# A change to a kernel

A Trainium2 kernel in raw Bass. Each change is traced through the code before it is run; then its result is given, and at the end why.

## The inputs

From the reference program:

~~~python
kernel_name = 'mk_seq_preln_d1_jaxref_r8_9956cf'
_drawn_inputs = setup_inputs
def setup_inputs(seed: int=0):
    np.random.seed(seed)
    _w = jnp.asarray
    def _L0_attn_setup():
        import jax, jax.numpy as jnp
        import numpy as np
        NUM_HEADS = 16
        EPS = 1e-06
        def _split_heads(t, h):
            b, s, d = t.shape
            return t.reshape(b, s, h, d // h).transpose(0, 2, 1, 3)
        key = jax.random.key(seed)
        ks = jax.random.split(key, 6)
        b, s, d = (4, 512, 128)
        scale = 1.0 / np.sqrt(d)
        return {'x': jax.random.normal(ks[0], (b, s, d), dtype=jnp.float32), 'wq': jax.random.normal(ks[1], (d, d), dtype=jnp.float32) * scale, 'wk': jax.random.normal(ks[2], (d, d), dtype=jnp.float32) * scale, 'wv': jax.random.normal(ks[3], (d, d), dtype=jnp.float32) * scale, 'wo': jax.random.normal(ks[4], (d, d), dtype=jnp.float32) * scale, 'bo': jnp.zeros((d,), dtype=jnp.float32)}
    _L0_attn_in = _L0_attn_setup()
    def _L0_ffn_setup():
        import jax, jax.numpy as jnp
        import numpy as np
        D_MODEL = 128
        N_EXPERTS = 16
        TOP_K = 2
        EXPERT_DIM = 128
        SHARED_DIM = 256
        B, T = (2, 128)
        key = jax.random.key(seed)
        ks = jax.random.split(key, 7)
        std = 0.02
        return {'x': jax.random.normal(ks[0], (B, T, D_MODEL), dtype=jnp.float32), 'router_w': jax.random.normal(ks[1], (N_EXPERTS, D_MODEL), dtype=jnp.float32) * std, 'gate_up_w': jax.random.normal(ks[2], (N_EXPERTS, D_MODEL, 2 * EXPERT_DIM), dtype=jnp.float32) * std, 'down_w': jax.random.normal(ks[3], (N_EXPERTS, EXPERT_DIM, D_MODEL), dtype=jnp.float32) * std, 'shared_gate_w': jax.random.normal(ks[4], (SHARED_DIM, D_MODEL), dtype=jnp.float32) * std, 'shared_up_w': jax.random.normal(ks[5], (SHARED_DIM, D_MODEL), dtype=jnp.float32) * std, 'shared_down_w': jax.random.normal(ks[6], (D_MODEL, SHARED_DIM), dtype=jnp.float32) * std}
    _L0_ffn_in = _L0_ffn_setup()
    _d = {'L0_attn_x': _L0_attn_in['x'], 'L0_attn_wq': _L0_attn_in['wq'], 'L0_attn_wk': _L0_attn_in['wk'], 'L0_attn_wv': _L0_attn_in['wv'], 'L0_attn_wo': _L0_attn_in['wo'], 'L0_attn_bo': _L0_attn_in['bo'], 'L0_ffn_router_w': _L0_ffn_in['router_w'], 'L0_ffn_gate_up_w': _L0_ffn_in['gate_up_w'], 'L0_ffn_down_w': _L0_ffn_in['down_w'], 'L0_ffn_shared_gate_w': _L0_ffn_in['shared_gate_w'], 'L0_ffn_shared_up_w': _L0_ffn_in['shared_up_w'], 'L0_ffn_shared_down_w': _L0_ffn_in['shared_down_w']}
    _x0 = _d['L0_attn_x']
    _d['L0_attn_x'] = jax.random.normal(jax.random.fold_in(jax.random.key(seed), 1), (16, 256, 128), dtype=_x0.dtype)
    del _x0
    return _d
def setup_inputs(seed=0):
    import zlib
    import numpy as np
    out = dict(_drawn_inputs(seed))
    spreads = {'L0_attn_bo': (0.0, 0.1)}
    factors = {'L0_attn_wq': 3.425,
     'L0_ffn_router_w': 8.0,
     'L0_ffn_gate_up_w': 8.0,
     'L0_ffn_down_w': 8.0,
     'L0_ffn_shared_gate_w': 6.899,
     'L0_ffn_shared_up_w': 6.837,
     'L0_ffn_shared_down_w': 6.81}
    for name, (base, spread) in spreads.items():
        noise = np.random.default_rng([zlib.crc32(name.encode()), seed]).standard_normal(out[name].shape)
        drawn = base * np.exp(spread * noise) if base else spread * noise
        out[name] = jnp.asarray(drawn.astype(out[name].dtype))
    for name, factor in factors.items():
        out[name] = (out[name] * factor).astype(out[name].dtype)
    return out
~~~

## The kernel

This version passes the check below. Parts that the changes do not touch are left out, as marked.

~~~python
import concourse.bass as bass
from concourse import mybir
from contextlib import ExitStack
P = 128
D = 128
HEADS = 16
HD = D // HEADS
BATCHES, SEQ = 16, 256
TOKENS = BATCHES * SEQ
EXPERTS, TOP_K = 16, 2
EXP_DIM = 128
SHARED = 256
LN_EPS, ATT_EPS = 1e-5, 1e-6
QUAD = 4
QTOK = QUAD * P
NQ = TOKENS // QTOK
SPQ = QTOK // SEQ
RK = D + HEADS
REGION = TOKENS + P
ROW = D + 2
PAIRS = TOP_K * TOKENS
BLOCKS = PAIRS // P
MAX_ITEMS = BLOCKS + EXPERTS - 1
BODY = 16
TURNS = -(-MAX_ITEMS // BODY)
ITEMS = TURNS * BODY
HALF = 2 * P
HALVES = TOKENS // HALF
AHEAD = 9
WLEAD, YLEAD = 4, 5
SPAN = 144
DONE_FIRST = 16
DUE = {3: (0,), 2: (1,), 1: (2, 3)}
PARTS = 3
PAD_ROWS = 8
YROW = D + 2
T_ROW, T_EXP, T_Y = 0, 1, 2
LAST = [b for b in range(BLOCKS) if b < 4 or b >= BLOCKS - 4 or b % 2 == 1]
C_IDENT, C_TRI, C_MASK = 0, P, 2 * P
C_IOTA = C_MASK + RK
C_BASE = C_IOTA + EXPERTS
C_SLOT = C_BASE + EXPERTS
C_CUM = C_SLOT + 1
C_STRICT = C_CUM + EXPERTS
C_ONE = C_STRICT + EXPERTS
C_BLOCK = C_ONE + EXPERTS
C_ALL = C_BLOCK + BLOCKS
W_Q, W_KV, W_O, W_R = 0, D, 3 * D, 4 * D
W_ALL = 4 * D + EXPERTS
F_EXP = 2 * EXP_DIM + D
F_SG = EXPERTS * F_EXP
F_SU = F_SG + SHARED
F_SD = F_SU + SHARED
F_ALL = F_SD + SHARED // P * D
def preln_block(nc, x, w_att, bo, w_ffn, consts, tokid, out):
    assert BODY % 2 == 0 and P == D == EXP_DIM and BLOCKS % PAD_ROWS == 0
    F32, BF16 = mybir.dt.float32, mybir.dt.bfloat16
    U32, I32 = mybir.dt.uint32, mybir.dt.int32
    ALU, ACT, AX = mybir.AluOpType, mybir.ActivationFunctionType, mybir.AxisListType
    x_v = x.rearrange("(q b p j) c -> q p b (j c)", b=SPQ, p=P, j=2)
    out_v = out.rearrange("(q b p j) c -> q p b (j c)", b=SPQ, p=P, j=2)
    with ExitStack() as ctx:
        def sb(name, shape, dt=F32):
            return ctx.enter_context(nc.sbuf_tensor(name, shape, dt))
        def pb(name, shape):
            return ctx.enter_context(nc.psum_tensor(name, shape, F32))
        def sem(name):
            return ctx.enter_context(nc.semaphore(name))
        routed = nc.dram_tensor("routed", ((EXPERTS + 1) * REGION, ROW), F32, kind="Internal").ap()
        results = nc.dram_tensor("results", (PAIRS, D), F32, kind="Internal").ap()
        res_v = results.rearrange("(q b p j k) c -> q p b (j k c)", b=SPQ, p=P, j=2, k=TOP_K)
        X = sb("X", [P, NQ * QTOK])
        X1 = sb("X1", [P, NQ * QTOK])
        ZT = sb("ZT", [P, NQ * QTOK])
        WA = sb("WA", [P, W_ALL])
        WF = sb("WF", [P, F_ALL])
        CN = sb("CN", [P, C_ALL])
        TOK = sb("TOK", [P, NQ * QUAD * TOP_K], U32)
# ... lines 79 to 83 left out
        ones = sb("ones", [P, P], BF16)
# ... lines 85 to 90 left out
        ZB = sb("ZB", [P, NQ * QUAD * TOP_K * ROW])
        Z = ZB[:, :].rearrange("p (q t k r) -> p q t k r", q=NQ, t=QUAD, k=TOP_K)
        YL = ZB[:, 0:NQ * TOP_K * QTOK].rearrange("p (q f) -> p q f", q=NQ)
        y_of = ZB[:, 0:NQ * TOP_K * QTOK].rearrange("p (q t k c) -> p q t k c", q=NQ, t=QUAD, k=TOP_K)
        XN = sb("XN", [P, 2, QUAD, D])
        XNT = sb("XNT", [P, 2, QTOK])
# ... lines 97 to 100 left out
        QF = sb("QF", [P, 2, QTOK])
        KF = sb("KF", [P, 2, QUAD, D])
        V = sb("V", [P, 2, QUAD, RK])
        KV = sb("KV", [P, SPQ, RK])
        den = sb("den", [P, QUAD, HEADS])
        rden = sb("rden", [P, QUAD, HEADS])
        att = sb("att", [P, QUAD, D])
        attT = sb("attT", [P, QTOK])
        c_stat = sb("c_stat", [P, QUAD, 6])
        c_mv = sb("c_mv", [P, QUAD, 2])
        c_rs = sb("c_rs", [P, 6, QUAD])
        top = sb("top", [P, QUAD, 8])
        top_i = sb("top_i", [P, QUAD, 8], U32)
        onehot = sb("onehot", [P, QUAD, TOP_K, EXPERTS])
        chosen = sb("chosen", [P, QUAD, EXPERTS], BF16)
        chosen_all = sb("chosen_all", [P, QUAD, EXPERTS], BF16)
        slot = sb("slot", [P, QUAD, EXPERTS])
        slot_k = sb("slot_k", [P, QUAD, TOP_K, EXPERTS])
        ROWS = sb("ROWS", [P, NQ, QUAD, TOP_K], U32)
        gate_e = sb("gate_e", [P, QUAD, TOP_K])
        gate_1 = sb("gate_1", [P, QUAD, TOP_K])
        pad = sb("pad", [P, PAD_ROWS, ROW])
        pad_at = sb("pad_at", [1, EXPERTS], I32)
        cnt_e = sb("cnt_e", [EXPERTS, P])
        ends_a = sb("ends_a", [EXPERTS, 2, P], I32)
        ends_b = sb("ends_b", [EXPERTS, 2, P], I32)
        top_b = sb("top_b", [EXPERTS, P])
        split = sb("split", [EXPERTS, P])
        before = sb("before", [P, EXPERTS])
        before_v = sb("before_v", [P, 2, EXPERTS])
        item = sb("item", [P, 3])
        item_b = sb("item_b", [P, 1])
        item_r = sb("item_r", [P, 2])
        within = sb("within", [P, len(LAST)], BF16)
        table_f = sb("table_f", [P, 3])
        table = sb("table", [1, 3, SPAN], I32)
        done = sb("done", [1, len(LAST)], I32)
        XS = sb("XS", [P, BODY, ROW])
        Y = sb("Y", [P, (BLOCKS + 1) * YROW])
        xhT = attT[:, :].rearrange("p (b a c) -> p b a c", b=2, a=2)
        sg, h = att[:, 0:2, :], att[:, 2:4, :]
        sh_s = [rq[:, :], rk[:, :, :].rearrange("p t c -> p (t c)")]
# ... lines 143 to 148 left out
        pZ = pb("pZ", [P, 512])
# ... lines 150 to 161 left out
        def banks_of(i):
            return early[i % 3] if i < AHEAD else late[i % 2]
        def down_bank(i):
            if AHEAD - 3 <= i < AHEAD:
                return early[i % 3][0 if i % 3 == 0 else 1][:, 0:2 * D]
            return banks_of(i)[0][:, 0:2 * D] if i == HALVES - 1 else pSD
# ... lines 168 to 170 left out
        s_ones, s_tri, s_bo, s_parts = sem("s_ones"), sem("s_tri"), sem("s_bo"), sem("s_parts")
        a_stats, a_aggr, a_rstd, a_norm = sem("a_stats"), sem("a_aggr"), sem("a_rstd"), sem("a_norm")
        a_ln, a_y, a_n1, a_n2 = sem("a_ln"), sem("a_y"), sem("a_n1"), sem("a_n2")
        a_shift = sem("a_shift")
        c_ln, c_y, c_n1, c_n2 = sem("c_ln"), sem("c_y"), sem("c_n1"), sem("c_n2")
        a_T, a_xT, a_q, a_kv = sem("a_T"), sem("a_xT"), sem("a_q"), sem("a_kv")
        a_rk, a_ek, a_rq, a_eq, a_v = sem("a_rk"), sem("a_ek"), sem("a_rq"), sem("a_eq"), sem("a_v")
        a_kf, a_qf = sem("a_kf"), sem("a_qf")
        b_kv, b_mask, b_num = sem("b_kv"), sem("b_mask"), sem("b_num")
        b_den, b_rden, b_att = sem("b_den"), sem("b_rden"), sem("b_att")
        b_T, b_aT, b_wo = sem("b_T"), sem("b_aT"), sem("b_wo")
        c_x1, c_stats, c_aggr, c_rstd = sem("c_x1"), sem("c_stats"), sem("c_aggr"), sem("c_rstd")
        c_shift, c_za = sem("c_shift"), sem("c_za")
        c_z, c_zdup, c_T, c_zT = sem("c_z"), sem("c_zdup"), sem("c_T"), sem("c_zT")
        c_lg, c_top, c_idx = sem("c_lg"), sem("c_top"), sem("c_idx")
        c_oh, c_ch, c_rank, c_cha = sem("c_oh"), sem("c_ch"), sem("c_rank"), sem("c_cha")
        c_slot, c_slotk, c_rows = sem("c_slot"), sem("c_slotk"), sem("c_rows")
        c_ge, c_g1, c_pay = sem("c_ge"), sem("c_g1"), sem("c_pay")
        scat = [sem("scat0"), sem("scat1"), sem("scat2")]
        t_cnt, t_cnts, t_end, t_int, t_shift, t_split = (sem("t_cnt"), sem("t_cnts"), sem("t_end"), sem("t_int"),
                                                         sem("t_shift"), sem("t_split"))
        t_cum, t_v, t_tab, t_row, t_table = sem("t_cum"), sem("t_v"), sem("t_tab"), sem("t_row"), sem("t_table")
        t_pad, t_still, t_pads, t_zero = sem("t_pad"), sem("t_still"), sem("t_pads"), sem("t_zero")
        xs = [sem(f"xs{j}") for j in range(BODY)]
        ysc = [sem(f"ysc{j}") for j in range(4)]
        s_T, s_xhT, s_gu, s_silu, s_h = sem("s_T"), sem("s_xhT"), sem("s_gu"), sem("s_silu"), sem("s_h")
        s_D, s_y, s_acc = sem("s_D"), sem("s_y"), sem("s_acc")
        h_gu, h_silu, h_h, h_d, h_add = sem("h_gu"), sem("h_silu"), sem("h_h"), sem("h_d"), sem("h_add")
        yl = [sem(f"yl{q}") for q in range(NQ)]
        c_sum, c_out, s_out = sem("c_sum"), sem("c_out"), sem("s_out")
        def wait(eng, semaphore, count):
            if not isinstance(count, int) or count > 0:
                eng.wait_ge(semaphore, count)
        def quad(t, q):
            return t[:, bass.ds(q * QTOK, QTOK)]
        def tiles(q):
            return range(q * QUAD, (q + 1) * QUAD)
        def wait_apart(eng, semaphore, count):
            eng.wait_ge(semaphore, count)
            eng.sem_inc(waited, 1)
        def has(s, lag):
            return 0 <= s - lag < NQ
        def values(eng, row, most):
            return nc.values_load_multi_w_load_instructions(
                row, engines=(eng.engine,), min_val=0, max_val=most,
                skip_runtime_bounds_check_because="the table is clamped where it is made")[1]
        block = ctx.enter_context(nc.Block())
        @block.sync
        def _(sp):
            for q in range(NQ):
                sp.dma_start(quad(X, q).rearrange("p (b f) -> p b f", b=SPQ), x_v[q]).then_inc(s_x[q], 16)
                if q == 2:
                    sp.dma_start(bo_row[:, :], bo.to_broadcast([PARTS, D])).then_inc(s_bo, 16)
            sp.dma_start(WF[:, :], w_ffn).then_inc(s_wf, 16)
            sp.wait_ge(t_pad, 1)
            for g in range(EXPERTS + 1):
                sp.dma_start(routed[g * REGION:g * REGION + P, :].rearrange("(p r) c -> p r c", r=PAD_ROWS),
                             pad[0:P // PAD_ROWS, :, :]).then_inc(t_still, 16)
            sp.dma_start(Y[:, 0:BLOCKS * YROW].rearrange("p (a f) -> p a f", f=PAD_ROWS * ROW),
                         pad[:, :, :].rearrange("p r c -> p (r c)").unsqueeze(1)
                         .to_broadcast([P, BLOCKS // PAD_ROWS, PAD_ROWS * ROW])).then_inc(t_zero, 16)
            sp.dma_start(Y[:, BLOCKS * YROW:], pad[:, 0, :]).then_inc(t_zero, 16)
            sp.wait_ge(t_still, 16 * (EXPERTS + 1))
            sp.wait_ge(t_pad, 2)
            for at in values(sp, pad_at[0:1, :], EXPERTS * REGION):
                sp.dma_start(routed[bass.ds(at, P), :], pad[:, 0, :]).then_inc(t_pads, 16)
            def rows(it):
                return values(sp, table[0:1, T_ROW, bass.ds(it * BODY, BODY)], EXPERTS * REGION)
            def load(it, at, first):
                for j in range(BODY):
                    if j % 2 == 0 and not first:
                        sp.wait_ge(s_acc, it * BODY + (j + 2 - BODY))
                    sp.dma_start(XS[:, j, :], routed[bass.ds(at[j], P), :]).then_inc(xs[j], 16)
            sp.wait_ge(t_table, 2)
            at = rows(0)
            sp.wait_ge(t_pads, 16 * EXPERTS)
            sp.wait_ge(scat[0], 16 * QUAD * TOP_K * NQ // 2)
            sp.wait_ge(scat[1], 16 * QUAD * TOP_K * (NQ // 2 - 1))
            sp.dma_start(XS[:, 0, :], routed[bass.ds(at[0], P), :]).then_inc(xs[0], 16)
            sp.wait_ge(scat[2], 16 * QUAD * TOP_K)
            for j in range(1, BODY):
                sp.dma_start(XS[:, j, :], routed[bass.ds(at[j], P), :]).then_inc(xs[j], 16)
            with sp.Fori(1, TURNS) as it:
                load(it, rows(it), False)
            for s_ in ysc:
                sp.wait_ge(s_, 16 * BLOCKS // 4)
            for q in range(NQ):
                sp.dma_start(YL[:, q, :].rearrange("p (b f) -> p b f", b=SPQ), res_v[q]).then_inc(yl[q], 16)
        @block.gpsimd
        def _(pool):
            for q in range(NQ):
                pool.wait_ge(c_rows, q + 1)
                pool.wait_ge(c_pay, q + 1)
                wait_apart(pool, c_zdup, q + 1)
                for t in range(QUAD):
                    for k in range(TOP_K):
                        nc.gpsimd.indirect_dma_start(
                            routed, bass.IndirectOffsetOnAxis(ap=ROWS[:, q, t, k:k + 1], axis=0),
                            Z[:, q, t, k, :], None).then_inc(scat[2 if q == NQ - 1 else q % 2], 16)
            pool.wait_ge(t_table, 2)
            need = []
            for part in (done[0:1, 0:DONE_FIRST], done[0:1, DONE_FIRST:]):
                need += nc.values_load_multi_w_load_instructions(part, engines=(pool.engine,), min_val=1, max_val=ITEMS)[1]
            for b in range(BLOCKS):
                if b == 0 or b - 1 in LAST:
                    wait_apart(pool, s_acc, need[sum(a < b for a in LAST)])
                nc.gpsimd.indirect_dma_start(
                    results, bass.IndirectOffsetOnAxis(ap=Y[:, b * YROW + D:b * YROW + D + 1].bitcast(U32), axis=0),
                    Y[:, b * YROW:b * YROW + D], None).then_inc(ysc[b % 4], 16)
        @block.scalar
        def _(act):
            act.dma_start(CN[:, :], consts).then_inc(s_cn, 16)
            act.dma_start(WA[:, :], w_att).then_inc(s_wa, 16)
            act.dma_start(TOK[:, :], tokid).then_inc(s_tok, 16)
            def rstd(mv, rs, aggr, ln, y, q, of=range(QUAD)):
                t = slice(of.start, of.stop)
                act.wait_ge(aggr, q + 1)
                nc.scalar.activation(rs[:, 0, t], mv[:, t, 1], ACT.Ln, bias=eps[:, 0:1]).then_inc(ln, 1)
                act.wait_ge(ln, q + 1)
                nc.scalar.activation(rs[:, 1, t], rs[:, 0, t], ACT.Exp, scale=-0.5).then_inc(y, 1)
            act.preload_act_table_set("natural_log_exp_and_others")
            def norm1(q):
                act.wait_ge(a_shift, q + 1)
                wait(act, a_T, q - 1)
                for t in range(QUAD):
                    i = nc.scalar.activation(XN[:, q % 2, t, :], X[:, bass.ds(q * QTOK + t * D, D)], ACT.Identity,
                                             bias=a_rs[:, 5, bass.ds(q * QUAD + t, 1)],
                                             scale=a_rs[:, 4, bass.ds(q * QUAD + t, 1)])
                i.then_inc(a_norm, 1)
            def norm2(q):
                act.wait_ge(c_shift, q + 1)
                for t in range(QUAD // 2, QUAD):
                    i = nc.scalar.activation(Z[:, q, t, 0, 0:D], X1[:, bass.ds(q * QTOK + t * D, D)], ACT.Identity,
                                             bias=c_rs[:, 5, t:t + 1], scale=c_rs[:, 4, t:t + 1])
                i.then_inc(c_za, 1)
            def tokens_t(q):
                act.wait_ge(a_T, q + 1)
                wait(act, a_q, q - 1)
                nc.scalar.copy(XNT[:, q % 2, :], pT[:, :]).then_inc(a_xT, 1)
            def step(s):
# ... lines 311 to 330 left out
                if last:
                    act.wait_ge(c_T, s - 1)
                    nc.scalar.copy(quad(ZT, s - 2), pZ[:, :]).then_inc(c_zT, 1)
                if this:
                    act.wait_ge(a_rq, s + 1)
# ... lines 336 to 345 left out
                if last:
                    act.wait_ge(c_top, s - 1)
                    wait(act, c_g1, s - 2)
                    nc.scalar.activation(gate_e[:, :, :], top[:, :, 0:TOP_K], ACT.Exp, scale=-1.0).then_inc(c_ge, 1)
                    if s == NQ + 1:
                        act.preload_act_table_set("silu_and_others")
# ... lines 352 to 356 left out
            for s in range(-1, NQ + 2):
                step(s)
            def item_t(n, j, rows=True, hid=True):
                a, b = (0 if rows else 1), (2 if hid else 1)
                act.wait_ge(s_T, n + 1)
                nc.scalar.copy(xhT[:, j % 2, a:b, :], pXH[j % 2][:, a:b, :]).then_inc(s_xhT, 1)
            def silu(n, j):
                act.wait_ge(s_gu, n + 1)
                nc.scalar.activation(sg[:, j % 2, :], pGU[j % 2][:, 0:EXP_DIM], ACT.Silu).then_inc(s_silu, 1)
            def shared(i):
                act.wait_ge(h_gu, i + 1)
                wait(act, h_h, i - 1)
                nc.scalar.activation(sh_s[i % 2], banks_of(i)[0], ACT.Silu).then_inc(h_silu, 1)
            for i in range(AHEAD):
                shared(i)
            def body(it, first):
                for j in range(BODY):
                    n = it * BODY + j
                    item_t(n, j, hid=not (first and j < 3))
                    if not (first and j < 1):
                        silu(n - 1, (j - 1) % BODY)
# ... lines 378 to 391 left out
        def _(dve):
# ... lines 393 to 397 left out
            nc.vector.memset(V[:, :, :, D:RK], 1.0).then_inc(s_ones, 1)
            def bn_stats(src, at, stat, stats, of=range(QUAD)):
                for t in of:
                    i = nc.vector.bn_stats(stat[:, t, :], src[:, bass.ds(at + t * D, D)])
                i.then_inc(stats, 1)
            def bn_aggr(stat, mv, stats, aggr, q, of=range(QUAD)):
                wait_apart(dve, stats, q + 1)
                for t in of:
                    i = nc.vector.bn_aggr(mv[:, t, :], stat[:, t, :])
                i.then_inc(aggr, 1)
            def newton1(mv, rs, y, n1, q, of=range(QUAD)):
                t = slice(of.start, of.stop)
                dve.wait_ge(y, q + 1)
                nc.vector.scalar_tensor_tensor(rs[:, 2, t], mv[:, t, 1], LN_EPS, rs[:, 1, t], ALU.add, ALU.mult).then_inc(n1, 1)
            def newton2(rs, n1, n2, q, of=range(QUAD)):
                t = slice(of.start, of.stop)
                dve.wait_ge(n1, q + 1)
                nc.vector.scalar_tensor_tensor(rs[:, 3, t], rs[:, 2, t], -0.5, rs[:, 1, t], ALU.mult, ALU.mult).then_inc(n2, 1)
            def newton3(rs, n2, rstd, q, of=range(QUAD)):
                t = slice(of.start, of.stop)
                dve.wait_ge(n2, q + 1)
                nc.vector.scalar_tensor_tensor(rs[:, 4, t], rs[:, 3, t], 1.5, rs[:, 1, t], ALU.add, ALU.mult).then_inc(rstd, 1)
            def shift1(q):
                t = slice(tiles(q).start, tiles(q).stop)
                dve.wait_ge(a_rstd, q + 1)
                nc.vector.scalar_tensor_tensor(a_rs[:, 5, t], a_mv[:, t, 0], -1.0, a_rs[:, 4, t], ALU.mult, ALU.mult).then_inc(a_shift, 1)
            def residual(q):
                dve.wait_ge(b_wo, q + 1)
                nc.vector.tensor_tensor(quad(X1, q), pO, quad(X, q), ALU.add).then_inc(c_x1, 1)
            def norm2(q):
                dve.wait_ge(c_rstd, q + 1)
                nc.vector.scalar_tensor_tensor(c_rs[:, 5, QUAD // 2:], c_mv[:, QUAD // 2:, 0], -1.0, c_rs[:, 4, QUAD // 2:],
                                               ALU.mult, ALU.mult).then_inc(c_shift, 1)
                for t in range(QUAD // 2):
                    i = nc.vector.tensor_scalar(Z[:, q, t, 0, 0:D], X1[:, bass.ds(q * QTOK + t * D, D)],
                                                c_mv[:, t, 0:1], c_rs[:, 4, t:t + 1], ALU.subtract, ALU.mult)
                i.then_inc(c_z, 1)
            def mask(q):
                dve.wait_ge(b_kv, q + 1)
                wait(dve, b_num, q)
                nc.vector.tensor_tensor(
                    KV[:, :, :], pKV[:, :, 0:RK],
                    CN[:, C_MASK:C_MASK + RK].unsqueeze(1).to_broadcast([P, SPQ, RK]), ALU.mult).then_inc(b_mask, 1)
            def denominators(q):
                dve.wait_ge(b_num, q + 1)
                nc.vector.tensor_scalar(den[:, :, :], pN[:, :, D:RK], ATT_EPS, None, ALU.add).then_inc(b_den, 1)
            def inverses(q):
                dve.wait_ge(b_den, q + 1)
                nc.vector.reciprocal(rden[:, :, :], den[:, :, :]).then_inc(b_rden, 1)
            def attend(q):
                dve.wait_ge(b_rden, q + 1)
                wait(dve, b_T, q)
                nc.vector.tensor_tensor(
                    att[:, :, :].rearrange("p t (h d) -> p t h d", d=HD),
                    pN[:, :, 0:D].rearrange("p t (h d) -> p t h d", d=HD),
                    rden[:, :, :].unsqueeze(3).to_broadcast([P, QUAD, HEADS, HD]), ALU.mult).then_inc(b_att, 1)
            def features_q(q, par):
                dve.wait_ge(a_eq, q + 1)
                wait(dve, b_num, q - 1)
                nc.vector.scalar_tensor_tensor(QF[:, par, :], pQ[:, :], 1.0, eq[:, :], ALU.add, ALU.max).then_inc(a_qf, 1)
            def features_k(q, par):
                dve.wait_ge(a_ek, q + 1)
                wait(dve, b_kv, q - 1)
                nc.vector.scalar_tensor_tensor(KF[:, par, :, :], pKVN[:, :, 0:D], 1.0, ek[:, :, :],
                                               ALU.add, ALU.max).then_inc(a_kf, 1)
            def largest(q):
                wait_apart(dve, c_lg, q + 1)
                for t in range(QUAD):
                    i = nc.vector.max(top[:, t, :], pL[:, t, :])
                i.then_inc(c_top, 1)
            def places(q):
                wait_apart(dve, c_top, q + 1)
                for t in range(QUAD):
                    i = nc.vector.max_index(top_i[:, t, :], top[:, t, :], pL[:, t, :])
                i.then_inc(c_idx, 1)
            def one_hot(q):
                dve.wait_ge(c_idx, q + 1)
                nc.vector.tensor_tensor(
                    onehot[:, :, :, :],
                    CN[:, C_IOTA:C_IOTA + EXPERTS].unsqueeze(1).unsqueeze(1).to_broadcast([P, QUAD, TOP_K, EXPERTS]),
                    top_i[:, :, 0:TOP_K].unsqueeze(3).to_broadcast([P, QUAD, TOP_K, EXPERTS]),
                    ALU.is_equal).then_inc(c_oh, 1)
            def choice(q):
                dve.wait_ge(c_oh, q + 1)
                nc.vector.tensor_tensor(chosen[:, :, :], onehot[:, :, 0, :], onehot[:, :, 1, :], ALU.add).then_inc(c_ch, 1)
            def gates1(q):
                dve.wait_ge(c_ge, q + 1)
                nc.vector.tensor_scalar(gate_1[:, :, :], gate_e[:, :, :], 1.0, None, ALU.add).then_inc(c_g1, 1)
            def gates2(q):
                dve.wait_ge(c_g1, q + 1)
                nc.vector.reciprocal(Z[:, q, :, :, D + 1], gate_1[:, :, :]).then_inc(c_pay, 1)
            def rows1(q):
                dve.wait_ge(c_rank, q + 1)
                nc.vector.tensor_tensor(
                    slot[:, :, :], pR,
                    CN[:, C_BASE:C_BASE + EXPERTS].unsqueeze(1).to_broadcast([P, QUAD, EXPERTS]), ALU.add).then_inc(c_slot, 1)
            def add_choice(q):
                dve.wait_ge(c_ch, q + 1)
                with nc.allow_low_precision("counts up to 8 are exact in bfloat16"):
                    nc.vector.tensor_tensor(chosen_all[:, :, :], chosen_all[:, :, :], chosen[:, :, :], ALU.add).then_inc(c_cha, 1)
            def rows2(q):
                dve.wait_ge(c_slot, q + 1)
                nc.vector.tensor_tensor(slot_k[:, :, :, :], onehot[:, :, :, :],
                                        slot[:, :, :].unsqueeze(2).to_broadcast([P, QUAD, TOP_K, EXPERTS]),
                                        ALU.mult).then_inc(c_slotk, 1)
            def rows3(q):
                dve.wait_ge(c_slotk, q + 1)
                with nc.allow_low_precision("row numbers are whole and below 2 ** 24"):
                    nc.vector.tensor_reduce(ROWS[:, q, :, :], slot_k[:, :, :, :], AX.X, ALU.add).then_inc(c_rows, 1)
            def statistics1(q):
                wait_apart(dve, s_x[q], 16)
                bn_stats(X, 0, a_stat, a_stats, tiles(q))
            def statistics2(q):
                bn_aggr(a_stat, a_mv, a_stats, a_aggr, q, tiles(q))
            def newton(q):
                newton1(a_mv, a_rs, a_y, a_n1, q, tiles(q))
                newton2(a_rs, a_n1, a_n2, q, tiles(q))
                newton3(a_rs, a_n2, a_rstd, q, tiles(q))
                shift1(q)
# ... lines 517 to 574 left out
            def bias_parts():
                dve.wait_ge(s_bo, 16)
                with nc.allow_low_precision("three bfloat16 parts that add up to the float32 number"):
                    nc.vector.tensor_copy(bo_part[:, 0, :], bo_row[:, :]).then_inc(s_parts, 1)
                    dve.wait_ge(s_parts, 1)
                    nc.vector.tensor_tensor(bo_rest[:, 0, :], bo_row[:, :], bo_part[:, 0, :], ALU.subtract).then_inc(s_parts, 1)
                    dve.wait_ge(s_parts, 2)
                    nc.vector.tensor_copy(bo_part[:, 1, :], bo_rest[:, 0, :]).then_inc(s_parts, 1)
                    dve.wait_ge(s_parts, 3)
                    nc.vector.tensor_tensor(bo_rest[:, 1, :], bo_rest[:, 0, :], bo_part[:, 1, :], ALU.subtract).then_inc(s_parts, 1)
                    dve.wait_ge(s_parts, 4)
                    nc.vector.tensor_copy(bo_part[:, 2, :], bo_rest[:, 1, :]).then_inc(s_parts, 1)
            def bias_rows():
                with nc.allow_low_precision("each row is one of the parts, unchanged"):
                    nc.vector.tensor_scalar(bo_sum[:, 0, :], bo_part[:, 0, :], ident[0:PARTS, 0:1], None, ALU.mult).then_inc(s_parts, 1)
                    for i in range(1, PARTS):
                        dve.wait_ge(s_parts, 5 + i)
                        nc.vector.scalar_tensor_tensor((bo_sum[:, 1, :], bo_parts[:, :])[i - 1], bo_part[:, i, :],
                                                       ident[0:PARTS, i:i + 1], bo_sum[:, i - 1, :],
                                                       ALU.mult, ALU.add).then_inc(s_parts, 1)
            statistics1(0)
            statistics2(0)
            dve.wait_ge(s_cn, 16)
            nc.vector.tensor_copy(tri[:, :], CN[:, C_TRI:C_TRI + P]).then_inc(s_tri, 1)
            newton(0)
            statistics1(1)
# ... lines 601 to 610 left out
            def hidden(n, j):
                dve.wait_ge(s_silu, n + 1)
                nc.vector.tensor_tensor(h[:, j % 2, :], pGU[j % 2][:, EXP_DIM:2 * EXP_DIM], sg[:, j % 2, :],
                                        ALU.mult).then_inc(s_h, 1)
            def gather(n, j, y):
                dve.wait_ge(s_D, n + 1)
                wait(dve, s_y, n)
                part = Y[:, bass.ds(y, D)]
                nc.vector.scalar_tensor_tensor(part, pY[j % 2], XS[:, j, D + 1:D + 2], part, ALU.mult, ALU.add).then_inc(s_y, 1)
            def gather_row(n, j, y):
                wait(dve, s_acc, n)
                index = Y[:, D:].bitcast(U32)[:, bass.ds(y, 1)]
                nc.vector.tensor_tensor(index, XS[:, j, D:D + 1], index, ALU.add).then_inc(s_acc, 1)
            def shared_h(i):
                dve.wait_ge(h_silu, i + 1)
                wait(dve, h_d, i - 1)
                nc.vector.tensor_tensor(sh_h[i % 2], banks_of(i)[1], sh_s[i % 2], ALU.mult).then_inc(h_h, 1)
            def shared_add(i):
                dve.wait_ge(h_d, i + 1)
                x1 = X1[:, bass.ds(i * HALF, HALF)]
                nc.vector.tensor_tensor(x1, down_bank(i), x1, ALU.add).then_inc(h_add, 1)
            dve.wait_ge(t_cnt, 1)
            nc.vector.tensor_tensor(pad_at[0:1, :], pZ[0:1, 256:256 + EXPERTS], CN[0:1, C_BASE:C_BASE + EXPERTS],
                                    ALU.add).then_inc(t_pad, 1)
            nc.vector.tensor_copy(cnt_e[:, :], pZ[0:EXPERTS, 0:P]).then_inc(t_cnts, 1)
            shared_h(0)
            dve.wait_ge(t_end, 1)
            end = pZ[0:EXPERTS, P:2 * P]
            nc.vector.tensor_scalar(ends_a[:, 0, :], end, float(P - 1), None, ALU.add)
            nc.vector.tensor_copy(ends_a[:, 1, :], end).then_inc(t_int, 1)
            dve.wait_ge(t_int, 1)
            nc.vector.tensor_single_scalar(ends_b[:, :, :], ends_a[:, :, :], 7, ALU.arith_shift_right).then_inc(t_shift, 1)
            dve.wait_ge(t_shift, 1)
            nc.vector.tensor_copy(top_b[:, :], ends_b[:, 0, :])
            nc.vector.tensor_tensor(split[:, :], ends_b[:, 0, :], ends_b[:, 1, :], ALU.subtract).then_inc(t_split, 1)
            shared_h(1)
            shared_add(0)
            dve.wait_ge(t_cum, 1)
            slot_id = CN[:, C_SLOT:C_SLOT + 1]
            nc.vector.tensor_scalar(before[:, :], pZ[:, 0:EXPERTS], slot_id, None, ALU.is_le).then_inc(t_v, 1)
            dve.wait_ge(t_v, 1)
            nc.vector.tensor_tensor(before_v[:, :, :], before[:, :].unsqueeze(1).to_broadcast([P, 2, EXPERTS]),
                                    pZ[:, EXPERTS:3 * EXPERTS].rearrange("p (a e) -> p a e", a=2), ALU.mult).then_inc(t_v, 1)
            nc.vector.tensor_reduce(item[:, 0:1], before[:, :], AX.X, ALU.add).then_inc(t_v, 1)
            dve.wait_ge(t_v, 3)
            nc.vector.tensor_reduce(item[:, 1:3], before_v[:, :, :], AX.X, ALU.add).then_inc(t_v, 1)
            nc.vector.tensor_scalar(table_f[:, T_EXP:T_EXP + 1], item[:, 0:1], float(EXPERTS - 1), float(F_EXP), ALU.min, ALU.mult)
            dve.wait_ge(t_v, 4)
            nc.vector.tensor_scalar(item_b[:, :], item[:, 1:2], -1.0, slot_id, ALU.mult, ALU.add).then_inc(t_v, 1)
            nc.vector.tensor_scalar(item_r[:, 0:1], item[:, 0:1], float(REGION), item[:, 2:3], ALU.mult, ALU.subtract).then_inc(t_v, 1)
            dve.wait_ge(t_v, 6)
            nc.vector.scalar_tensor_tensor(item_r[:, 1:2], item_b[:, :], float(P), item_r[:, 0:1], ALU.mult, ALU.add).then_inc(t_v, 1)
            nc.vector.tensor_scalar(table_f[:, T_Y:T_Y + 1], item_b[:, :], float(BLOCKS), float(YROW), ALU.min, ALU.mult)
            nc.vector.tensor_scalar(within[:, :], CN[:, C_BLOCK:C_BLOCK + len(LAST)], item_b[:, :], None, ALU.is_ge)
            dve.wait_ge(t_v, 7)
            nc.vector.tensor_scalar(table_f[:, T_ROW:T_ROW + 1], item_r[:, 1:2], float(P), float(EXPERTS * REGION),
                                    ALU.add, ALU.min).then_inc(t_tab, 1)
            shared_h(2)
            shared_add(1)
# ... lines 670 to 681 left out
            dve.wait_ge(t_zero, 32)
            def body(it, first):
                y = values(dve, table[0:1, T_Y, bass.ds(it * BODY, BODY)], BLOCKS * YROW)
                for j in range(BODY):
                    n = it * BODY + j
                    if not (first and j < YLEAD):
                        gather(n - YLEAD, (j - YLEAD) % BODY, y[j])
                    if not (first and j < 2):
                        hidden(n - 2, (j - 2) % BODY)
                    if not (first and j < YLEAD):
                        gather_row(n - YLEAD, (j - YLEAD) % BODY, y[j])
# ... lines 693 to 701 left out
            def total(q):
                dve.wait_ge(yl[q], 16)
                dve.wait_ge(h_add, 2 * q + 2)
                x1 = quad(X1, q).rearrange("p (t c) -> p t c", t=QUAD)
                nc.vector.tensor_tensor(x1, x1, y_of[:, q, :, 0, :], ALU.add).then_inc(c_sum, 1)
                dve.wait_ge(c_sum, q + 1)
                nc.vector.tensor_tensor(x1, x1, y_of[:, q, :, 1, :], ALU.add).then_inc(c_out, 1)
            for i in range(AHEAD, HALVES):
                shared_h(i)
# ... lines 711 to 720 left out
        def _(pe):
            def hold(bank, count):
                for _ in range(count):
                    nc.tensor.matmul(bank[:, :], ones[:, :], ones[:, :].unsqueeze(1).to_broadcast([P, QUAD, P]),
                                     start=True, stop=True)
# ... lines 726 to 729 left out
            def shared_gu(i, parts=range(4)):
                if i >= AHEAD:
                    wait(pe, h_h, i - 1)
                else:
                    wait(pe, h_h, i - 2)
                for part in parts:
                    f, w0, bank = part // 2, (F_SG, F_SU)[part % 2], banks_of(i)[part % 2]
                    l = nc.tensor.matmul(bank[:, f * HALF:(f + 1) * HALF], WF[:, w0 + f * P:w0 + (f + 1) * P],
                                         ZT[:, bass.ds(i * HALF, HALF)], start=True, stop=True)
                    if part == 3:
                        l.then_inc(h_gu, 1)
            def shared_d(i, free=0):
                pe.wait_ge(h_h, i + 1)
                wait(pe, h_add, i - free)
                for t in range(HALF // P):
                    for f in range(2):
                        l = nc.tensor.matmul(down_bank(i)[:, t * D:(t + 1) * D],
                                             sh_h[i % 2][:, f * HALF + t * P:f * HALF + (t + 1) * P],
                                             WF[:, F_SD + f * D:F_SD + (f + 1) * D], start=(f == 0), stop=(f == 1))
                l.then_inc(h_d, 1)
            def tokens_t(q):
                pe.wait_ge(a_norm, q + 1)
                wait(pe, a_xT, q)
                for t in range(QUAD):
                    i = nc.tensor.transpose(pT[:, t * P:(t + 1) * P], XN[:, q % 2, t, :], ident)
                i.then_inc(a_T, 1)
            def state(q):
                pe.wait_ge(a_kf, q + 1)
                pe.wait_ge(a_v, q + 1)
                wait(pe, b_aT, q)
                for b in range(SPQ):
                    for j in range(2):
                        i = nc.tensor.matmul(pKV[:, b, 0:RK], KF[:, q % 2, 2 * b + j, :],
                                             V[:, q % 2, 2 * b + j, :], start=(j == 0), stop=(j == 1))
                i.then_inc(b_kv, 1)
            def keys(q):
                pe.wait_ge(a_xT, q + 1)
                wait(pe, a_kf, q)
                wait(pe, a_v, q)
                for t in range(QUAD):
                    i = nc.tensor.matmul(pKVN[:, t, :], XNT[:, q % 2, t * P:(t + 1) * P], WA[:, W_KV:W_KV + 2 * D],
                                         start=True, stop=True)
                i.then_inc(a_kv, 1)
            def queries(q):
                wait(pe, a_qf, q)
                nc.tensor.matmul(pQ[:, :], WA[:, W_Q:W_Q + D], XNT[:, q % 2, :], start=True, stop=True).then_inc(a_q, 1)
            def numerators(q):
                pe.wait_ge(a_qf, q + 1)
                pe.wait_ge(b_mask, q + 1)
                wait(pe, b_att, q)
                wait(pe, c_x1, q)
                for t in range(QUAD):
                    i = nc.tensor.matmul(pN[:, t, 0:RK], QF[:, q % 2, t * P:(t + 1) * P], KV[:, t // 2, :],
                                         start=True, stop=True)
                i.then_inc(b_num, 1)
            def z_t(q):
                pe.wait_ge(c_z, q + 1)
                pe.wait_ge(c_za, q + 1)
                wait(pe, c_slot, q)
                for t in range(QUAD):
                    i = nc.tensor.transpose(pZ[:, t * P:(t + 1) * P], Z[:, q, t, 0, 0:D], ident)
                i.then_inc(c_T, 1)
            def logits(q):
                pe.wait_ge(c_zT, q + 1)
                for t in range(QUAD):
                    at = q * QTOK + t * P
                    i = nc.tensor.matmul(pL[:, t, :], ZT[:, at:at + P], WA[:, W_R:W_R + EXPERTS], start=True, stop=True)
                i.then_inc(c_lg, 1)
            def att_t(q):
                pe.wait_ge(b_att, q + 1)
                for t in range(QUAD):
                    i = nc.tensor.transpose(pAT[:, t * P:(t + 1) * P], att[:, t, :], ident)
                i.then_inc(b_T, 1)
            def output(q):
                pe.wait_ge(s_parts, 8)
                nc.tensor.matmul(pO[:, :], ones[0:PARTS, :], bo_parts[:, :].unsqueeze(1).to_broadcast([PARTS, QUAD, D]),
                                 start=True, stop=False)
                pe.wait_ge(b_aT, q + 1)
                for t in range(QUAD):
                    i = nc.tensor.matmul(pO[:, t * P:(t + 1) * P], attT[:, t * P:(t + 1) * P], WA[:, W_O:W_O + D],
                                         start=False, stop=(t == QUAD - 1))
                i.then_inc(b_wo, 1)
# ... lines 812 to 877 left out
            for s in range(NQ + 3):
                step(s)
            def transposes(n, it, j, rows=True, hid=True):
                if rows:
                    pe.wait_ge(xs[j], it * 16 + 16)
                if rows:
                    i = nc.tensor.transpose(pXH[j % 2][:, 0, :], XS[:, j, 0:D], ident)
                if hid:
                    pe.wait_ge(s_h, n - 2)
                    i = nc.tensor.transpose(pXH[j % 2][:, 1, :], h[:, (j - 3) % 2, :], ident)
                i.then_inc(s_T, 1)
            def gate_up(n, j, w):
                pe.wait_ge(s_xhT, n + 1)
                nc.tensor.matmul(pGU[j % 2][:, 0:2 * EXP_DIM], xhT[:, j % 2, 0, :],
                                 WF[:, bass.ds(w, 2 * EXP_DIM)], start=True, stop=True).then_inc(s_gu, 1)
            def down(n, j, w, paired=True):
                if not paired:
                    pe.wait_ge(s_xhT, n + 4)
                wait(pe, s_y, n - 1)
                nc.tensor.matmul(pY[j % 2], xhT[:, (j + 3) % 2, 1, :], WF[:, 2 * EXP_DIM:][:, bass.ds(w, D)],
                                 start=True, stop=True).then_inc(s_D, 1)
            def experts(it, count):
                return values(pe, table[0:1, T_EXP, bass.ds(it * BODY, count)], (EXPERTS - 1) * F_EXP)
            def body(it, first):
                w = experts(it, BODY + WLEAD)
                for j in range(BODY):
                    n = it * BODY + j
                    transposes(n, it, j, hid=not (first and j < 3))
                    if not (first and j < 1):
                        gate_up(n - 1, (j - 1) % BODY, w[j + 3])
                    if first and j == 4:
                        pe.wait_ge(h_add, AHEAD)
                    if not (first and j < 4):
                        down(n - 4, (j - 4) % BODY, w[j])
            hold(pAT, 4)
            pe.wait_ge(c_cha, NQ)
            pe.wait_ge(c_slot, NQ)
            for t in range(QUAD):
                nc.tensor.matmul(pZ[0:EXPERTS, 0:P], chosen_all[:, t, :], ones[:, :], start=(t == 0), stop=(t == QUAD - 1))
            for t in range(QUAD):
                i = nc.tensor.matmul(pZ[0:1, 256:256 + EXPERTS], ones[:, 0:1], chosen_all[:, t, :],
                                     start=(t == 0), stop=(t == QUAD - 1))
            i.then_inc(t_cnt, 1)
            hold(pAT, 2)
            pe.wait_ge(t_cnts, 1)
            nc.tensor.matmul(pZ[0:EXPERTS, P:2 * P], CN[0:EXPERTS, C_CUM:C_CUM + EXPERTS], cnt_e[:, :],
                             start=True, stop=True).then_inc(t_end, 1)
            hold(pAT, 3)
            shared_d(0)
            shared_gu(3)
            pe.wait_ge(t_split, 1)
            pe.wait_ge(t_pad, 2)
            nc.tensor.matmul(pZ[:, 0:2 * EXPERTS], split[:, :], CN[0:EXPERTS, C_STRICT:C_STRICT + 2 * EXPERTS],
                             start=True, stop=False)
            nc.tensor.matmul(pZ[:, 0:EXPERTS], top_b[:, :], CN[0:EXPERTS, C_ONE:C_ONE + EXPERTS], start=False, stop=True)
            nc.tensor.matmul(pZ[:, 2 * EXPERTS:3 * EXPERTS], cnt_e[:, :], CN[0:EXPERTS, C_ONE:C_ONE + EXPERTS],
                             start=True, stop=True).then_inc(t_cum, 1)
            shared_d(1)
            shared_gu(4)
            pe.wait_ge(t_tab, 1)
            for a in (T_ROW, T_EXP, T_Y):
                nc.tensor.matmul(pZ[0:1, (a + 1) * P:(a + 2) * P], table_f[:, a:a + 1], ident, start=True, stop=True)
            nc.tensor.matmul(pZ[0:1, 64:64 + len(LAST)], ones[:, 0:1], within[:, :], start=True, stop=True).then_inc(t_row, 1)
            for i in range(2, AHEAD):
                shared_d(i, max(0, i - (AHEAD - 4)))
# ... lines 943 to 962 left out
def kernel(L0_attn_x, L0_attn_wq, L0_attn_wk, L0_attn_wv, L0_attn_wo, L0_attn_bo, L0_ffn_router_w,
# ... lines 964 to 969 left out
    w_att = np.ascontiguousarray(np.concatenate(
        [t(L0_attn_wq), t(L0_attn_wk), t(L0_attn_wv), t(L0_attn_wo), t(L0_ffn_router_w)], axis=1))
    experts = np.concatenate([np.asarray(L0_ffn_gate_up_w), np.asarray(L0_ffn_down_w)], axis=2)
    experts = experts.transpose(1, 0, 2).reshape(P, -1)
    s_down = t(L0_ffn_shared_down_w).reshape(SHARED // P, P, D).transpose(1, 0, 2).reshape(P, -1)
    w_ffn = np.ascontiguousarray(np.concatenate(
        [experts, t(L0_ffn_shared_gate_w), t(L0_ffn_shared_up_w), s_down], axis=1))
    i, c = np.arange(P)[:, None], np.arange(P)[None, :]
    e = np.arange(EXPERTS)[None, :]
    consts = np.zeros((P, C_ALL), f32)
    consts[:, C_IDENT:C_IDENT + P] = i == c
    consts[:, C_TRI:C_TRI + P] = i < c
    consts[:, C_MASK:C_MASK + D] = i // HD == c // HD
    consts[:, C_MASK + D:C_MASK + RK] = i // HD == e
    consts[:, C_IOTA:C_IOTA + EXPERTS] = e
    consts[:, C_BASE:C_BASE + EXPERTS] = P + e * REGION
    consts[:, C_SLOT:C_SLOT + 1] = i
    consts[0:EXPERTS, C_CUM:C_CUM + EXPERTS] = i[:EXPERTS] <= e
    consts[0:EXPERTS, C_STRICT:C_STRICT + EXPERTS] = i[:EXPERTS] < e
    consts[0:EXPERTS, C_ONE:C_ONE + EXPERTS] = i[:EXPERTS] == e
    consts[:, C_BLOCK:C_BLOCK + len(LAST)] = np.array(LAST, f32)[None, :]
    q, b, j, k = np.meshgrid(np.arange(NQ), np.arange(SPQ), np.arange(2), np.arange(TOP_K), indexing="ij")
    tokid = ((q * QTOK + b * SEQ + j) * TOP_K + k).reshape(1, -1) + 2 * TOP_K * i
    arrays = {
        "x": np.ascontiguousarray(np.asarray(L0_attn_x).reshape(TOKENS, D)),
        "w_att": w_att,
        "bo": np.ascontiguousarray(np.asarray(L0_attn_bo).reshape(1, D)),
        "w_ffn": w_ffn,
        "consts": consts,
        "tokid": tokid.astype(np.uint32),
    }
    nc = bacc.Bacc("TRN2", target_bir_lowering=False, num_devices=1)
    args = [nc.dram_tensor(n, a.shape, mybir.dt.from_np(a.dtype), kind="ExternalInput").ap() for n, a in arrays.items()]
    out = nc.dram_tensor("out", (TOKENS, D), mybir.dt.float32, kind="ExternalOutput").ap()
    preln_block(nc, *args, out)
    r = run_bass_kernel_spmd(nc, [arrays], core_ids=[0])
    return r.results[0]["out"].reshape(BATCHES, SEQ, D)
~~~

## The check

Each version is built for the chip and then run in the instruction-level simulator with its race detector on. The run must end, and the outputs must be finite and agree with the reference within bounds. A version can fail by a data race, a semaphore race, a deadlock, NaN or inf, wrong values, a read of memory that it has not written, or a refusal by the build. The simulator fills memory that was never written with NaN and refuses most reads of bytes that still belong to an earlier tile.

## Change 1, to the kernel above

~~~diff
--- before.py
+++ after.py
@@ -26,9 +26,10 @@
 ITEMS = TURNS * BODY
 HALF = 2 * P
 HALVES = TOKENS // HALF
-AHEAD = 9
+AHEAD = 8
 WLEAD, YLEAD = 4, 5
 SPAN = 144
+FIRST = 3
 DONE_FIRST = 16
 DUE = {3: (0,), 2: (1,), 1: (2, 3)}
 PARTS = 3
@@ -44,7 +45,8 @@
 C_STRICT = C_CUM + EXPERTS
 C_ONE = C_STRICT + EXPERTS
 C_BLOCK = C_ONE + EXPERTS
-C_ALL = C_BLOCK + BLOCKS
+C_FIRST = C_BLOCK + BLOCKS
+C_ALL = C_FIRST + FIRST
 W_Q, W_KV, W_O, W_R = 0, D, 3 * D, 4 * D
 W_ALL = 4 * D + EXPERTS
 F_EXP = 2 * EXP_DIM + D
@@ -121,6 +123,10 @@
         gate_1 = sb("gate_1", [P, QUAD, TOP_K])
         pad = sb("pad", [P, PAD_ROWS, ROW])
         pad_at = sb("pad_at", [1, EXPERTS], I32)
+        first_all = sb("first_all", [1, EXPERTS + 1])
+        first_count = sb("first_count", [1, 1])
+        first_late = sb("first_late", [1, FIRST])
+        first_need = sb("first_need", [1, FIRST], I32)
         cnt_e = sb("cnt_e", [EXPERTS, P])
         ends_a = sb("ends_a", [EXPERTS, 2, P], I32)
         ends_b = sb("ends_b", [EXPERTS, 2, P], I32)
@@ -186,11 +192,13 @@
         c_oh, c_ch, c_rank, c_cha = sem("c_oh"), sem("c_ch"), sem("c_rank"), sem("c_cha")
         c_slot, c_slotk, c_rows = sem("c_slot"), sem("c_slotk"), sem("c_rows")
         c_ge, c_g1, c_pay = sem("c_ge"), sem("c_g1"), sem("c_pay")
-        scat = [sem("scat0"), sem("scat1"), sem("scat2")]
+        scat, scat_last = [sem("scat0"), sem("scat1")], sem("scat_last")
+        rows_in = sem("rows_in")
         t_cnt, t_cnts, t_end, t_int, t_shift, t_split = (sem("t_cnt"), sem("t_cnts"), sem("t_end"), sem("t_int"),
                                                          sem("t_shift"), sem("t_split"))
         t_cum, t_v, t_tab, t_row, t_table = sem("t_cum"), sem("t_v"), sem("t_tab"), sem("t_row"), sem("t_table")
         t_pad, t_still, t_pads, t_zero = sem("t_pad"), sem("t_still"), sem("t_pads"), sem("t_zero")
+        t_first = sem("t_first")
         xs = [sem(f"xs{j}") for j in range(BODY)]
         ysc = [sem(f"ysc{j}") for j in range(4)]
         s_T, s_xhT, s_gu, s_silu, s_h = sem("s_T"), sem("s_xhT"), sem("s_gu"), sem("s_silu"), sem("s_h")
@@ -236,22 +244,26 @@
                 sp.dma_start(routed[bass.ds(at, P), :], pad[:, 0, :]).then_inc(t_pads, 16)
             def rows(it):
                 return values(sp, table[0:1, T_ROW, bass.ds(it * BODY, BODY)], EXPERTS * REGION)
-            def load(it, at, first):
+            def load(it, at):
                 for j in range(BODY):
-                    if j % 2 == 0 and not first:
+                    if j % 2 == 0:
                         sp.wait_ge(s_acc, it * BODY + (j + 2 - BODY))
                     sp.dma_start(XS[:, j, :], routed[bass.ds(at[j], P), :]).then_inc(xs[j], 16)
             sp.wait_ge(t_table, 2)
             at = rows(0)
+            sp.wait_ge(t_first, 4)
+            need = nc.values_load_multi_w_load_instructions(first_need[0:1, :], engines=(sp.engine,), min_val=1,
+                                                            max_val=2)[1]
             sp.wait_ge(t_pads, 16 * EXPERTS)
-            sp.wait_ge(scat[0], 16 * QUAD * TOP_K * NQ // 2)
-            sp.wait_ge(scat[1], 16 * QUAD * TOP_K * (NQ // 2 - 1))
-            sp.dma_start(XS[:, 0, :], routed[bass.ds(at[0], P), :]).then_inc(xs[0], 16)
-            sp.wait_ge(scat[2], 16 * QUAD * TOP_K)
-            for j in range(1, BODY):
+            for j in range(FIRST):
+                sp.wait_ge(rows_in, need[j])
+                sp.dma_start(XS[:, j, :], routed[bass.ds(at[j], P), :]).then_inc(xs[j], 16)
+            sp.wait_ge(rows_in, 1)
+            sp.wait_ge(scat_last, 16 * QUAD * TOP_K)
+            for j in range(FIRST, BODY):
                 sp.dma_start(XS[:, j, :], routed[bass.ds(at[j], P), :]).then_inc(xs[j], 16)
             with sp.Fori(1, TURNS) as it:
-                load(it, rows(it), False)
+                load(it, rows(it))
             for s_ in ysc:
                 sp.wait_ge(s_, 16 * BLOCKS // 4)
             for q in range(NQ):
@@ -263,14 +275,20 @@
                 pool.wait_ge(c_pay, q + 1)
                 wait_apart(pool, c_zdup, q + 1)
                 for t in range(QUAD):
+                    if q == NQ - 1 and t == 2:
+                        pool.wait_ge(scat[0], 16 * QUAD * TOP_K * NQ // 2)
+                        pool.wait_ge(scat[1], 16 * QUAD * TOP_K * (NQ // 2 - 1))
+                        pool.sem_inc(rows_in, 1)
                     for k in range(TOP_K):
                         nc.gpsimd.indirect_dma_start(
                             routed, bass.IndirectOffsetOnAxis(ap=ROWS[:, q, t, k:k + 1], axis=0),
-                            Z[:, q, t, k, :], None).then_inc(scat[2 if q == NQ - 1 else q % 2], 16)
+                            Z[:, q, t, k, :], None).then_inc(scat[q % 2] if q < NQ - 1 else scat_last, 16)
             pool.wait_ge(t_table, 2)
             need = []
             for part in (done[0:1, 0:DONE_FIRST], done[0:1, DONE_FIRST:]):
                 need += nc.values_load_multi_w_load_instructions(part, engines=(pool.engine,), min_val=1, max_val=ITEMS)[1]
+            wait_apart(pool, scat_last, 16 * QUAD * TOP_K)
+            pool.sem_inc(rows_in, 1)
             for b in range(BLOCKS):
                 if b == 0 or b - 1 in LAST:
                     wait_apart(pool, s_acc, need[sum(a < b for a in LAST)])
@@ -632,7 +650,16 @@
             dve.wait_ge(t_cnt, 1)
             nc.vector.tensor_tensor(pad_at[0:1, :], pZ[0:1, 256:256 + EXPERTS], CN[0:1, C_BASE:C_BASE + EXPERTS],
                                     ALU.add).then_inc(t_pad, 1)
+            nc.vector.tensor_copy(first_all[:, :], pZ[0:1, 256:273]).then_inc(t_first, 1)
             nc.vector.tensor_copy(cnt_e[:, :], pZ[0:EXPERTS, 0:P]).then_inc(t_cnts, 1)
+            dve.wait_ge(t_first, 1)
+            nc.vector.tensor_tensor(first_count[:, :], first_all[:, 0:1], first_all[:, EXPERTS:], ALU.subtract).then_inc(t_first, 1)
+            dve.wait_ge(t_first, 2)
+            nc.vector.tensor_scalar(first_late[:, :], CN[0:1, C_FIRST:C_FIRST + FIRST], first_count[:, :], None,
+                                    ALU.is_gt).then_inc(t_first, 1)
+            dve.wait_ge(t_first, 3)
+            nc.vector.tensor_scalar(first_need[:, :], first_late[:, :], 1.0, None,
+                                    ALU.add).then_inc(t_first, 1)
             shared_h(0)
             dve.wait_ge(t_end, 1)
             end = pZ[0:EXPERTS, P:2 * P]
@@ -917,6 +944,9 @@
             for t in range(QUAD):
                 i = nc.tensor.matmul(pZ[0:1, 256:256 + EXPERTS], ones[:, 0:1], chosen_all[:, t, :],
                                      start=(t == 0), stop=(t == QUAD - 1))
+            for t in range(QUAD):
+                i = nc.tensor.matmul(pZ[0:1, 272:272 + EXPERTS], ones[:, 0:1], chosen[:, t, :],
+                                     start=(t == 0), stop=(t == QUAD - 1))
             i.then_inc(t_cnt, 1)
             hold(pAT, 2)
             pe.wait_ge(t_cnts, 1)
@@ -988,6 +1018,7 @@
     consts[0:EXPERTS, C_STRICT:C_STRICT + EXPERTS] = i[:EXPERTS] < e
     consts[0:EXPERTS, C_ONE:C_ONE + EXPERTS] = i[:EXPERTS] == e
     consts[:, C_BLOCK:C_BLOCK + len(LAST)] = np.array(LAST, f32)[None, :]
+    consts[:, C_FIRST:C_FIRST + FIRST] = P * (np.arange(FIRST, dtype=f32) + 1)[None, :]
     q, b, j, k = np.meshgrid(np.arange(NQ), np.arange(SPQ), np.arange(2), np.arange(TOP_K), indexing="ij")
     tokid = ((q * QTOK + b * SEQ + j) * TOP_K + k).reshape(1, -1) + 2 * TOP_K * i
     arrays = {
~~~

### Trace

1. The diff, in order.
   - `AHEAD` goes from 9 to 8. `FIRST = 3` is new.
   - CN gains 3 columns at `C_FIRST`.
   - New SBUF tensors: `first_all` [1,17], `first_count` [1,1], `first_late` [1,3], `first_need` [1,3] int32.
   - `scat[2]` becomes `scat_last`. Semaphores `rows_in` and `t_first` are new.
   - SP: `load` loses `first`. The first three XS loads are gated by register waits on `rows_in`, and the others by `scat_last`.
   - Pool: waits and a `rows_in` increment inside quad 7. A second increment follows the `done` loads.
   - DVE: a copy from pZ 256:273 and three small operations.
   - PE: a third count group, into pZ[0:1, 272:288].
   - Host: the values 128, 256, 384.

2. `AHEAD`, early part. Which banks do the early halves use? HALVES = 16. `banks_of` gives `early[i % 3]` for i = 0..7.
   - `down_bank` took i = 6, 7, 8, meaning early[0][0], early[1][1], early[2][1]. It now takes i = 5, 6, 7, meaning early[2][1], early[0][0], early[1][1]. The set is the same.
   - Does a later early gate-up overwrite one of them? Half 5's would be half 8, which uses `late[0]`. Halves 9 and 10 are late too.
   - Has the bank been read? `shared_d(5)` waits `h_h` 6, after `shared_h(5)` read the up bank and, before it, ACT's Silu read the gate bank.
   - pSD: i = 2, 3, 4 wait `h_add` 2, 3, 4. For i = 5, 6, 7, `max(0, i - 4)` is 1, 2, 3, so each waits 4, and none writes pSD. Half 4's result stays there until its add, as half 5's did before.

3. Entry to the expert loop. `shared_d(7)` waits `h_h` 8, so every early gate and up bank has been read. Only the adds of 5, 6, 7 can be pending, in the same three banks as before. PE waits `h_add` AHEAD = 8 at j == 4, before the first `down`. DVE, ACT and PE must agree on the count. ACT uses `range(AHEAD)`, PE `range(2, AHEAD)`, DVE `range(AHEAD, HALVES)`. DVE's early loop tail (670-681) is left out.

4. Late part. Halves 8..15 now start at `late[0]`, `sh_h[0]` instead of index 1. `shared_gu(8)` waits `h_h` 7, already met. `shared_h(8)` waits `h_d` 7, so `sh_h[0]`'s reader, half 6, is done. Half 15 still uses late[1][0] for its down result. Whether late[0] is released by the last expert items when half 8 starts depends on the aliases (150-161) and the tail (943-962), which are left out. The printed lines neither show nor exclude a clash, so this stays open as residual risk.

5. PE's third group. Does it disturb the second? Columns 256:272 and 272:288 are disjoint. Its `start=True` clears written bits in the bank for quadrant 0, not data, as the Trainium skill states on PSUM. The earlier groups are closed by then, so no later accumulation needs their bits. `t_cnt` now hangs on the last matmul of the third group; matmuls complete in program order, so it covers all three.

6. What does `chosen` hold then? PE waits `c_cha` 8. `add_choice(7)` ran after `c_ch` 8, so `chosen` is quad 7's and nothing overwrites it afterwards. `chosen_all` includes quad 7. Both operands are bf16 and the counts are small whole numbers.

7. DVE chain. `first_all` reads columns 256..272, all written: element 0 is the total of expert 0 and element 16 is quad 7's share. `first_count` is the difference. `first_late[j] = 128(j+1) > first_count`, and `first_need[j]` is 1 or 2, exact in int32. `t_first` is waited at 1, 2, 3 before each dependent read, so no same-engine read is stale. The scalar pointer is [1,1] fp32 in SBUF and the inputs are on partition 0. All are legal.

8. Can PE write the pZ bank while `first_all` is being read? The next pZ matmul waits `t_cnts`, incremented by the copy to `cnt_e` that follows on DVE's strict FIFO. Columns 256 up are rewritten only after `t_tab`, much later on DVE, after the `t_first` self-waits. Closed by those waits.

9. SP's need values. `sp.wait_ge(t_first, 4)` precedes the load of `first_need`, whose write brings the fourth increment. The bounds 1..2 are true. SP keeps 16 row values plus 3; Pool keeps 36 `done` values (4 + 28 + 4), so the number of registers is not unusual. Register counts in waits are already used by Pool.

10. Pool's counts. NQ = 8. Quads 0, 2, 4, 6 give `scat[0]` 4·128 = 512, and the wait is 16·4·2·8//2 = 512. Quads 1, 3, 5 give 384, and the wait is 128·3 = 384. `scat_last` receives 8·16 = 128 and is waited at 128. All are full totals, so no partial completion meets them. Both `rows_in` increments are Pool's, in order: the first after quads 0..6 have landed, the second after quad 7.

11. Do early loads read rows still being scattered? For need 1, expert 0 has at least 128(j+1) rows from quads 0..6. Expert 0 comes first, so item j is its block j at row 128 + 128j, from the table formula, which for expert 0 gives b·P + P. Quad 7's ranks follow the `chosen_all` running count, so its rows start at 128 + `first_count`, past the end of that load. With `first_count` = 383, item 2 gets need 2 and waits; with 384 it spans slots 256..383 and is complete. If expert 0 had under 128 rows, all three would need 2 and wait for everything. The rank matmuls are in left-out lines, but c_rank, slot and add_choice fit this. The old code loaded item 0 with only quads 0..6 awaited, without any count test; the new test is stricter.

12. Is the order carried to SP? DMA completions are seen by Pool, Pool increments `rows_in`, and SP waits on it. Items 3..15 wait `rows_in` 1 plus `scat_last` 128 directly, which covers all scatters. Pads are covered by `t_pads` 256. Turns 1..4 wait `s_acc` from 2 at it = 1, j = 0 (16 + 2 - 16), unchanged.

13. Cycle? SP with need 2 waits for Pool, which waits `t_table`, then `scat_last`. Neither needs SP's item loads. Pool's first `s_acc` wait comes after the second increment, so items can proceed.

14. Resources. About two more semaphores are added to fewer than 150. CN and the new tensors add 27 floats, some 108 bytes a partition; the full total cannot be formed with allocations left out. `consts` has C_ALL columns and the new ones are filled from `FIRST`.

15. Weighing. No printed step yields a fault. The riskiest new access is the XS[1] and XS[2] load beside quad 7's scatters, closed by `sp.wait_ge(rows_in, need[j])` with `need` from `first_count`. What remains is the parity shift of the late halves against unseen bank aliases, where a data race would be the likely form. The forecast is a pass.

Verdict before the run: it passes the check (chance of passing: 77 in 100).

### Result

The version passed the check. It also gave the right result on a Trainium2 chip.

## Why change 1 passed

A near version failed with a data race:

~~~text
PsumBankConflict: PSUM bank conflict (core 0): PE WRITE(pZ) and the earlier DVE READ(pZ) both use PSUM bank 7, partitions 0-31, and nothing orders them: the earlier instruction is DVE instruction #411 and engine PE is only synchronized with DVE instructions through #410.
Prior Instruction I-2631 : DVE TensorCopy out=[dt.float32@first_late_set:[[3, 1], [1, 1]]] in=[dt.float32@pZ_set+272:[[512, 1], [1, 1]]]  update:S[t_first]++1
[cut]
~~~

From that version to this one (the hunks that bear on the fault; 4 others are left out):

~~~diff
--- before.py
+++ after.py
@@ -124,4 +124,5 @@
         pad = sb("pad", [P, PAD_ROWS, ROW])
         pad_at = sb("pad_at", [1, EXPERTS], I32)
+        first_all = sb("first_all", [1, EXPERTS + 1])
         first_count = sb("first_count", [1, 1])
         first_late = sb("first_late", [1, FIRST])
@@ -644,14 +651,14 @@
             nc.vector.tensor_tensor(pad_at[0:1, :], pZ[0:1, 256:256 + EXPERTS], CN[0:1, C_BASE:C_BASE + EXPERTS],
                                     ALU.add).then_inc(t_pad, 1)
+            nc.vector.tensor_copy(first_all[:, :], pZ[0:1, 256:273]).then_inc(t_first, 1)
             nc.vector.tensor_copy(cnt_e[:, :], pZ[0:EXPERTS, 0:P]).then_inc(t_cnts, 1)
-            nc.vector.tensor_copy(first_late[0:1, 0:1], pZ[0:1, 272:273]).then_inc(t_first, 1)
             dve.wait_ge(t_first, 1)
-            nc.vector.tensor_tensor(first_count[:, :], pZ[0:1, 256:257], first_late[0:1, 0:1], ALU.subtract).then_inc(t_first, 1)
+            nc.vector.tensor_tensor(first_count[:, :], first_all[:, 0:1], first_all[:, EXPERTS:], ALU.subtract).then_inc(t_first, 1)
             dve.wait_ge(t_first, 2)
             nc.vector.tensor_scalar(first_late[:, :], CN[0:1, C_FIRST:C_FIRST + FIRST], first_count[:, :], None,
                                     ALU.is_gt).then_inc(t_first, 1)
             dve.wait_ge(t_first, 3)
-            nc.vector.tensor_scalar(first_need[:, :], first_late[:, :], float(16 * QUAD * TOP_K - 1), 1.0,
-                                    ALU.mult, ALU.add).then_inc(t_first, 1)
+            nc.vector.tensor_scalar(first_need[:, :], first_late[:, :], 1.0, None,
+                                    ALU.add).then_inc(t_first, 1)
             shared_h(0)
             dve.wait_ge(t_end, 1)
~~~

The result rests on when DVE's reads of pZ end. PE's next write into that bank, the matmul into `pZ[0:EXPERTS, P:2 * P]`, waits only for `pe.wait_ge(t_cnts, 1)`, and the copy to `cnt_e` raises `t_cnts`. Every earlier DVE read is covered by it; a later one is not.

The near version copied `pZ[0:1, 272:273]` into `first_late` after that copy. The message names this TensorCopy as DVE instruction #411 and says that PE is synchronized only through #410, likely the `cnt_e` copy. It also read `pZ[0:1, 256:257]` later still, for `first_count`.

Here `first_all` takes columns 256 to 272 before the `cnt_e` copy, and `first_count` is formed from SBUF. The columns differ from those PE writes (128 to 255), but that gives no protection: the message reports bank 7, partitions 0-31, and the Trainium skill states that different addresses in one bank and quadrant still collide. The rule comes from the message and the skill; the order comes from the code.

The other new path is closed too. `need[j]` is 1 only when quads 0 to 6 already fill block j of expert 0, and Pool raises `rows_in` to 1 only after their scatters have landed. Otherwise SP waits for 2, after `scat_last` has reached 128.

The trace in hindsight. The forecast was right. Step 8 decided it: it names `t_cnts`, the `cnt_e` copy after the new read and DVE's FIFO order, which is exactly what the near version lacked. Steps 10 and 11 close the row loads.

Step 3 claims more than its wait shows: "Only the adds of 5, 6, 7 can be pending". `shared_d(7)` waits `h_add` 4, which covers adds 0 to 3, so by that wait alone add 4, from `pSD`, could be pending too. Its wait for `h_h` 8 also covers every add that DVE issues before `shared_h(7)`; the printed order (`shared_h(2)`, then `shared_add(1)`) suggests that add 4 is among them, but the lines that would show it (670-681) are left out. The wait for `h_add` 8 before the first `down` covers it.

Steps 4 and 14 rested on left-out lines, and step 11 partly. The pass shows no race in the simulated run from the changed parity of the late halves, and that the build found room; the chip run gave the right result.

To carry over. When a new read of a PSUM bank is added on one engine, check that it stands before the instruction whose increment lets PE write that bank again, even where the columns differ. A read placed after that increment needs its own order.
